# A change to a kernel

A Trainium2 kernel in raw Bass. Each change is traced through the code before it is run; then its result is given, and at the end why.

## The inputs

From the reference program:

~~~python
kernel_name = 'mk_xattn_ffn_d2_seqx_r8_d050d2'
~~~

The reference program's inputs, by name, type and shape:

~~~text
x: float32 [16, 128, 128]
ctx_1024: float32 [16, 128, 128]
fside_BxSx4_0: float32 [16, 128, 4]
L0_xattn_Wq: float32 [1024, 128]
L0_xattn_bq: float32 [1024]
L0_xattn_Wk: float32 [1024, 128]
L0_xattn_bk: float32 [1024]
L0_xattn_Wv: float32 [1024, 128]
L0_xattn_bv: float32 [1024]
L0_xattn_Wo: float32 [128, 1024]
L0_xattn_bo: float32 [128]
L0_xattn_Wg: float32 [16, 8]
L0_xattn_bg: float32 [16]
L0_ffn_w1: float32 [512, 128]
L0_ffn_b1: float32 [512]
L0_ffn_w2: float32 [128, 512]
L0_ffn_b2: float32 [128]
L1_xattn_igate_kernel: float32 [384, 8]
L1_xattn_igate_bias: float32 [8]
L1_xattn_fgate_kernel: float32 [384, 8]
L1_xattn_fgate_bias: float32 [8]
L1_ffn_router_w: float32 [128, 16]
L1_ffn_gate_w: float32 [16, 128, 64]
L1_ffn_up_w: float32 [16, 128, 64]
L1_ffn_down_w: float32 [16, 64, 128]
L1_ffn_shared_gate_w: float32 [128, 128]
L1_ffn_shared_up_w: float32 [128, 128]
L1_ffn_shared_down_w: float32 [128, 128]
~~~

## The kernel

This version passes the check below. Parts that the changes do not touch are left out, as marked.

~~~python
from contextlib import ExitStack
import math
import concourse.bass as bass
from concourse import mybir
F32 = mybir.dt.float32
BF16 = mybir.dt.bfloat16
F16 = mybir.dt.float16
ALU = mybir.AluOpType
ACT = mybir.ActivationFunctionType
AX = mybir.AxisListType
P = 128
B = 16
# ... lines 13 to 16 left out
HG = 4
# ... lines 18 to 28 left out
E1 = 16
FX = 64
EC = E1 * FX // P
# ... lines 32 to 42 left out
NSPLIT = 3
def after(eng, sem, value):
    if isinstance(value, int) and value <= 0:
        return
    eng.wait_ge(sem, value)
# ... lines 48 to 53 left out
    def add(self, ins):
        self.n += 1
        ins.then_inc(self.sem, 1)
    def sync(self):
        self.eng.wait_ge(self.sem, self.n)
    def then(self, ins):
        self.add(ins)
        self.sync()
# ... lines 62 to 72 left out
def build(nc, T, out, stage):
    ctx = ExitStack()
    with ctx:
        def sb(name, shape, dt=F32, where=ctx):
            return where.enter_context(nc.sbuf_tensor(name, shape, dt))
# ... lines 78 to 81 left out
        identb = sb("identb", [P, P], BF16)
# ... lines 83 to 85 left out
        steps = dict(dve=Order(ctx.enter_context(nc.semaphore("dve_order"))),
                     pool=Order(ctx.enter_context(nc.semaphore("pool_order"))),
                     asked=ctx.enter_context(nc.semaphore("sqrt_asked")),
                     shift=sb("ln_shift", [P, B]),
                     shift_ready=ctx.enter_context(nc.semaphore("ln_shift_ready")),
                     dve_xn=ctx.enter_context(nc.semaphore("dve_xn")),
                     act_xn=ctx.enter_context(nc.semaphore("act_xn")),
                     given=ctx.enter_context(nc.semaphore("sqrt_given")),
                     spent=[])
        later = dict(
# ... lines 96 to 104 left out
            rw=sb("rw", [P, E1]),
            moe_w2=sb("moe_w2", [P, 3, 2, NC, P], F16),
            rw2=sb("rw2", [P, 2, E1], F16),
            rowmax=sb("rowmax", [P, B, 1]),
            gk=sb("gk", [P, 3, 2, H1]),
            gb=sb("gb", [P, 2, H1]),
            gate_in=ctx.enter_context(nc.semaphore("gate_in")),
            ffn_in=ctx.enter_context(nc.semaphore("ffn_in")),
            moe_in=ctx.enter_context(nc.semaphore("moe_in")),
# ... lines 114 to 119 stand in the diff
        with for_attention:
            attention_phases(nc, T, sb, for_attention, x_sb, ctx_sb, ctxT2, ident, identb, bnst, mv, rstd,
                             later, steps)
        for name, shape, dt in (("order_i", [P, E1], mybir.dt.int32), ("desc", [P, E1], F32),
                                ("coefT", [P, B, P], BF16), ("spread", [P, EC, 2, FX], BF16)):
            later[name] = sb(name, shape, dt)
        with ExitStack() as for_mlstm:
            ahead = dict(
# ... lines 128 to 131 left out
                kS_in=for_mlstm.enter_context(nc.semaphore("ml_kS_in")),
                rows_set=for_mlstm.enter_context(nc.semaphore("ml_rows_set")),
            )
            if stage >= 2:
                with ExitStack() as scope:
                    ffn_phase(nc, T, sb, scope, x_sb, ctx_sb, ctxT2, ident, identb, bnst, mv, rstd, steps, later,
                              ahead)
            if stage >= 3:
                with ExitStack() as scope:
                    mlstm_phase(nc, T, sb, scope, x_sb, ctx_sb, ctxT2, ident, identb, bnst, mv, rstd, steps, later,
                                ahead)
        if stage >= 4:
            with ExitStack() as scope:
                moe_phase(nc, sb, scope, x_sb, ident, identb, bnst, mv, rstd, steps, later, out)
        else:
            s_out = ctx.enter_context(nc.semaphore("s_out"))
# ... lines 148 to 152 left out
def attention_phases(nc, T, sb, scope, x_sb, ctx_sb, ctxT2, ident, identb, bnst, mv, rstd, later, steps):
# ... lines 154 to 173 left out
    with ExitStack() as prep:
        prepare_phase(nc, T, sb, prep, x_sb, ctx_sb, ctxT2, ident, identb, bnst, mv, rstd, steps, **buf)
    with ExitStack() as loop:
        attention_loop(nc, T, sb, loop, x_sb, ctxT2, identb, ident, bnst, mv, later, steps, **buf)
def prepare_phase(nc, T, sb, scope, x_sb, ctx_sb, ctxT2, ident, identb, bnst, mv, rstd, steps,
# ... lines 179 to 255 left out
    def flat(a):
        return a.rearrange("p g m -> p (g m)")
# ... lines 258 to 263 left out
    def columns_of_places():
        return place[:, :, 0:2].unsqueeze(3).to_broadcast([P, B, 2, GN])
    def spun_bank(c):
        return psB[:, c % 4].rearrange("p (j h) m -> p j (h m)", j=2)
    with nc.Block() as block:
# ... lines 269 to 277 left out
        def _(act):
# ... lines 279 to 283 left out
            nc.scalar.copy(half_of_kinds(0), columns_of_places()).then_inc(kinds_ready, 1)
            def beta_out(t):
                act.wait_ge(beta_psum, t + 1)
                nc.scalar.copy(beta[:, 4 * t:4 * t + 4], psB[:, t]).then_inc(beta_ready, 1)
# ... lines 288 to 306 left out
            def spun_high(c):
# ... lines 308 to 310 left out
                nc.scalar.copy(spun_hi[:, c % 4], psB[:, c % 4].rearrange("p a m -> p (a m)")
# ... lines 312 to 337 left out
            nc.scalar.copy(spin_hi[:], angle[:]).then_inc(spin_hi_ready, 1)
            nc.scalar.preload_act_table(ACT.Exp)
            act.wait_ge(wave_ready, 1)
            nc.scalar.copy(emb2[:, 0, 0], wave[:, 0]).then_inc(emb_hi, 1)
# ... lines 342 to 348 left out
        def _(pool):
# ... lines 350 to 352 left out
            order.add(g.memset(identb[:], 0.0))
# ... lines 354 to 356 left out
            g.affine_select(out=identb[:], in_=identb[:], compare_op=ALU.not_equal, fill=1.0,
# ... lines 358 to 363 left out
            pool.dma_start(bo_in[:], T["L0_xattn_bo"].rearrange("(o n) -> o n", o=1)
                           .to_broadcast([P, P])).then_inc(bias_in, 16)
# ... lines 366 to 371 left out
            order.then(g.tensor_tensor(kron[:], wgp[:].unsqueeze(2).to_broadcast([P, H0, GN]),
                                       delta32[:].unsqueeze(1).to_broadcast([P, H0, GN]), ALU.mult))
            order.then(g.tensor_copy(kron2[:, 0], kron[:]))
            order.add(g.tensor_tensor(kron2[:, 1], kron[:], kron2[:, 0], ALU.subtract))
            pool.wait_ge(lnshift_ready, 1)
            for t in range(4):
                b = 4 * t + 2
                g.tensor_scalar(xn[:, b], x_sb[:, b], mv[:, b, 0:1], rstd[:, b:b + 1],
                                ALU.subtract, ALU.mult).then_inc(xn_pool, 1)
            pool.wait_ge(mix2_ready, 1)
            g.tensor_tensor(mixer[:], mix2[:].unsqueeze(2).to_broadcast([P, H0, HALF, TERMS]),
                            batch8[:].unsqueeze(1).unsqueeze(3).to_broadcast([P, H0, HALF, TERMS]),
                            ALU.mult).then_inc(mixer_ready, 1)
            pool.wait_ge(emb_hi, 1)
            order.add(g.tensor_tensor(emb2[:, 0, 1], wave[:, 0], emb2[:, 0, 0], ALU.subtract))
            pool.wait_ge(spin2_ready, 1)
            order.add(g.tensor_tensor(spin[:].rearrange("p (j q) m -> p j q m", j=2),
                                      spin2[:].rearrange("p (j m) -> p j m", j=2).unsqueeze(2)
                                      .to_broadcast([P, 2, HALF, P]),
                                      batch8[:].unsqueeze(1).unsqueeze(3).to_broadcast([P, 2, HALF, P]), ALU.mult))
        @block.vector
        def _(dve):
# ... lines 394 to 399 left out
            v.tensor_copy(repeat[:].rearrange("p g (k n) -> p g k n", n=GN),
                          ident[:].rearrange("p (g n) -> p g n", n=GN).unsqueeze(2)
                          .to_broadcast([P, NG, NG, GN])).then_inc(repeat_ready, 1)
            dve.wait_ge(box_in, 16)
            order.add(v.tensor_tensor(place[:, :, 0:2], box[:, :, 0:2], box[:, :, 2:4], ALU.add))
            order.add(v.tensor_tensor(place[:, :, 2:4], box[:, :, 2:4], box[:, :, 0:2], ALU.subtract))
# ... lines 406 to 414 left out
            for part in range(NSPLIT):
                order.add(v.tensor_copy(sizes[:, :, 4 * part:4 * part + 4].rearrange("p b (t d) -> p b t d", d=2),
                                        area[:].unsqueeze(3).to_broadcast([P, B, 2, 2])))
            order.sync()
            v.engine_nop().then_inc(sizes_ready, 1)
            order.add(v.tensor_reduce(wave4[:], term[:, 0:12].rearrange("p (a f) -> p f a", a=NSPLIT),
# ... lines 421 to 428 left out
            for a, kind in enumerate((6, 2)):
                order.add(v.tensor_copy(wide[:, a, 0:12].rearrange("h (n t d) -> h n t d", n=NSPLIT, d=2),
                                        wgh[:, kind:kind + 2].unsqueeze(1).unsqueeze(3)
                                        .to_broadcast([H0, NSPLIT, 2, 2])))
            order.add(v.tensor_copy(wide[:, 0, 12:14], wgh[:, 8:9].to_broadcast([H0, 2])))
            for k in range(2):
                order.add(v.tensor_copy(wgk[:, 2 * k:2 * k + 2], wgh[:, 4 * k:4 * k + 2].unsqueeze(2)
                                        .to_broadcast([H0, 2, GN])))
            order.sync()
            v.tensor_copy(wider[:], wide[:].unsqueeze(2).to_broadcast([H0, 2, HALF, TERMS])
# ... lines 439 to 441 left out
            order.then(v.tensor_tensor(picked[:], picks, kind2[:].unsqueeze(1).to_broadcast([P, NG * B * 2, 2]),
# ... lines 443 to 452 left out
            for b in range(2):
                for g in range(NG):
                    order.add(v.tensor_scalar(arg[:, b, g], beta[:, b], alpha[:, b, g:g + 1], gamma[:, b, g:g + 1],
                                              ALU.subtract, ALU.mult))
# ... lines 457 to 472 left out
            order.add(v.tensor_tensor(less_mix[:], less_mix[:], term[:, 13:14], ALU.subtract))
# ... lines 474 to 483 left out
            def low_half(n):
                dve.wait_ge(hi_ready, n + 1)
                hi, lo, up = halves(n)
                v.scalar_tensor_tensor(out=lo, in0=psT[:, n % 3], scalar=up, in1=hi, op0=ALU.mult,
                                       op1=ALU.subtract).then_inc(lo_ready, 1)
# ... lines 489 to 496 left out
            v.scalar_tensor_tensor(out=flat(mix2[:]), in0=flat(mix_hi[:]), scalar=less_mix[:, 0:1],
                                   in1=flat(mix[:, 0]), op0=ALU.mult, op1=ALU.add).then_inc(mix2_ready, 1)
# ... lines 499 to 506 left out
            v.scalar_tensor_tensor(out=rounds[:], in0=rounds[:], scalar=ROUND, in1=turned[:], op0=ALU.subtract,
                                   op1=ALU.subtract).then_inc(rounds_ready, 1)
# ... lines 509 to 513 left out
            v.scalar_tensor_tensor(out=flat(whole[:].rearrange("p b g m -> p (b g) m")),
                                   in0=flat(whole[:].rearrange("p b g m -> p (b g) m")), scalar=ROUND,
                                   in1=flat(turns[:].rearrange("p b g m -> p (b g) m")), op0=ALU.subtract,
                                   op1=ALU.subtract).then_inc(frac_ready, 1)
            for t in range(4):
                for b in range(4 * t, 4 * t + XN_DVE):
                    v.tensor_scalar(xn[:, b], x_sb[:, b], mv[:, b, 0:1], rstd[:, b:b + 1],
                                    ALU.subtract, ALU.mult).then_inc(xn_dve, 1)
# ... lines 522 to 626 left out
def attention_loop(nc, T, sb, scope, x_sb, ctxT2, identb, ident, bnst, mv, later, steps,
                   xT2, wT2, woT, kron2, spin, spun, biasT, bo_row, beta, alpha, gamma, least2,
                   arg, turns, whole, wave, emb2, vx2):
    def sem(name):
        return scope.enter_context(nc.semaphore(name))
# ... lines 632 to 634 left out
    prob = sb("prob", [P, 2, HG, P], F32, scope)
# ... lines 636 to 640 left out
    def bank(name):
        return scope.enter_context(nc.psum_tensor(name, [P, HG, P], F32))
# ... lines 643 to 669 left out
    def flat(a):
        return a.rearrange("p g m -> p (g m)")
    def pair_flat(a):
        return a.rearrange("p b g m -> p (b g m)")
    with nc.Block() as block:
# ... lines 675 to 691 left out
        def _(pool):
            nc.clear_and_free_semaphores(steps["spent"])
            def gated():
                pool.sem_inc(pool_gate, 1)
            def low_emb(g, par):
                pool.wait_ge(emb_hi, g)
                gated()
                nc.gpsimd.tensor_tensor(emb2[:, par, 1], wave[:, par], emb2[:, par, 0],
                                        ALU.subtract).then_inc(emb_lo_odd if par else emb_lo_even, 2)
            def low_gprob(b, u):
                pool.wait_ge(gphi_ready, UN * b + u + 1)
                gated()
                nc.gpsimd.tensor_tensor(gprob2[:, u % 2, 1], gprob[:, u % 2], gprob2[:, u % 2, 0],
                                        ALU.subtract).then_inc(gplo_ready, 1)
            def add_bias(t):
                rows = x_sb[:, 4 * t:4 * t + 4]
# ... lines 708 to 720 left out
        def _(pe):
            mm_ = nc.tensor.matmul
# ... lines 723 to 873 left out
        def _(act):
# ... lines 875 to 886 left out
            def attT_out(b, half, frm):
                act.wait_ge(attT_psum, 2 * b + half + 1)
                after(act, op_psum, b)
                nc.scalar.copy(attT[:, 4 * half:4 * half + 4], aux[frm][:]).then_inc(attT_ready, 1)
            def gprob_hi(b, u):
                act.wait_ge(gprob_ready, UN * b + u + 1)
                after(act, pv_psum, UN * b + u - 1)
                nc.scalar.copy(gprob2[:, u % 2, 0], gprob[:, u % 2]).then_inc(gphi_ready, 1)
# ... lines 895 to 908 left out
            def high_emb(g, par):
                after(act, wave_ready, g - 1)
                after(act, geo_psum, UN * (g - 1))
                nc.scalar.copy(emb2[:, par, 0], wave[:, par]).then_inc(emb_hi, 1)
# ... lines 913 to 962 left out
        def _(dve):
# ... lines 964 to 988 left out
            def v_lo(b, par, half):
                dve.wait_ge(vhi_ready, 2 * b + half + 1)
                v.tensor_tensor(vx2[:, par, 1, 8 * half:8 * half + 8, 0:DK],
                                aux[half][:].rearrange("p a m -> p (a m)").rearrange("p (h e) -> p h e", e=DK),
                                vx2[:, par, 0, 8 * half:8 * half + 8, 0:DK], ALU.subtract).then_inc(v_ready, 1)
# ... lines 994 to 1016 left out
            def fraction(g, par):
                dve.wait_ge(whole_ready, g - 1)
                dve.wait_ge(turns_ready, g - 1)
                v.scalar_tensor_tensor(out=flat(whole[:, par]), in0=flat(whole[:, par]), scalar=ROUND,
                                       in1=flat(turns[:, par]), op0=ALU.subtract,
                                       op1=ALU.subtract).then_inc(frac_ready, 1)
# ... lines 1023 to 1108 left out
def layernorm_all(v, steps, count, order, dve, first, bnst, mv, rstd, eps=LN_EPS):
# ... lines 1110 to 1117 left out
def dve_normalises(v, steps, t, xn, x_sb, mv, rstd):
    for b in range(4 * t, 4 * t + 4 - ACT_XN):
        v.tensor_scalar(xn[:, b], x_sb[:, b], mv[:, b, 0:1], rstd[:, b:b + 1],
                        ALU.subtract, ALU.mult).then_inc(steps["dve_xn"], 1)
# ... lines 1122 to 1131 left out
def stack_part(eng, dest, halves, place, part, sem, chunks=range(GH1)):
    for c in chunks:
        for a in range(2):
            row = HW1 * (2 * c + a)
            at = 64 * a + HW1 * place
            eng.dma_start(dest[at:at + HW1, c], halves[row:row + HW1, part]).then_inc(sem, 16)
def ffn_phase(nc, T, sb, scope, x_sb, ctx_sb, ctxT2, ident, identb, bnst, mv, rstd, steps, later, ahead):
    TG = 4
    NT = B // TG
    BY_ACT = (2, 2, 2, FC)
    def sem(name):
        return scope.enter_context(nc.semaphore(name))
# ... lines 1144 to 1163 left out
    psY = [scope.enter_context(nc.psum_tensor(f"psFY{i}", [P, TG * P], F32)) for i in range(2)]
# ... lines 1165 to 1174 left out
    with nc.Block() as block:
        @block.sync
        def _(sp):
            gk, gb, w_in = later["gk"], later["gb"], later["gate_in"]
            for k, name in enumerate(("L1_xattn_igate", "L1_xattn_fgate")):
                with nc.allow_non_contiguous_dma(reason="small gate weights, once"):
                    sp.dma_start(gk[:, :, k], T[name + "_kernel"].rearrange("(s p) h -> p s h", p=P)).then_inc(w_in, 16)
                sp.dma_start(gb[:, k], T[name + "_bias"].rearrange("(o h) -> o h", o=1)
                             .to_broadcast([P, H1])).then_inc(w_in, 16)
# ... lines 1184 to 1192 left out
        def _(act):
# ... lines 1194 to 1196 left out
            nc.scalar.copy(q1T[:], psW[:, :, 0:P]).then_inc(qT_ready, 1)
            act_normalises(nc, act, steps, 1, xn, x_sb, rstd)
            act.wait_ge(qT_psum, 2)
            nc.scalar.copy(q2T[:], psW[:, :, 0:P]).then_inc(qT_ready, 1)
# ... lines 1201 to 1220 left out
            for t in range(NT):
# ... lines 1222 to 1224 left out
                nc.scalar.activation(xf[:, t % 2], psY[t % 2][:], ACT.Identity, bias=sc2[:, 1:2],
# ... lines 1226 to 1229 left out
            nc.scalar.copy(ahead["v2"][:, 0, :, :, 0:HW1], ctx_sb[:].rearrange("p b (h e) -> p b h e", h=H1))
        @block.vector
        def _(dve):
# ... lines 1233 to 1244 left out
            order.then(v.tensor_tensor(rowmax, rowmax, mv[:, :, 0], ALU.subtract))
# ... lines 1246 to 1251 left out
            def quant_bias(bias, sc, rc):
# ... lines 1253 to 1255 left out
                order.then(v.tensor_scalar(bias, bias, ROUND, None, ALU.subtract))
                order.then(v.tensor_tensor(bias, bias, sc, ALU.mult))
            for t in range(NT):
                dve.wait_ge(xf_ready, t + 1)
                order.then(v.tensor_scalar(xf[:, t % 2], xf[:, t % 2], 255.0, ROUND, ALU.min, ALU.add))
                v.tensor_scalar(xq[:, TG * t:TG * t + TG].rearrange("p b d -> p (b d)"), xf[:, t % 2], ROUND,
                                None, ALU.subtract).then_inc(xq_ready, 1)
# ... lines 1263 to 1275 left out
            def whole(t):
                order.sync()
                dve.wait_ge(hr_ready, sum(BY_ACT[:t + 1]))
                v.tensor_scalar(hq[:, t], hid[:, t], ROUND, 255.0, ALU.subtract, ALU.min).then_inc(hq_ready, 1)
# ... lines 1280 to 1304 left out
        def _(pe):
            mm_ = nc.tensor.matmul
            def widest(k):
                pe.wait_ge(top_ready, k + 1)
                mm_(psR[:], top[:, k:k + 1].to_broadcast([P, P]), ident[:], start=True,
                    stop=True).then_inc(top_psum, 1)
            for k, q in enumerate((q1, q2)):
# ... lines 1312 to 1314 left out
                for c in range(FC):
                    mm = nc.tensor.transpose(psW[:, c, 0:P], q[:, c], identb[:])
# ... lines 1317 to 1327 left out
            for t in range(NT):
                pe.wait_ge(xq_ready, t + 1)
                for c in range(FC):
# ... lines 1331 to 1333 left out
                    mm_(psH[n % 2][:], q1T[:, c], xq[:, TG * t:TG * t + TG], start=True,
                        stop=True).then_inc(h_psum, 1)
            widest(1)
            def second(t):
# ... lines 1338 to 1340 left out
                for c in range(FC):
                    mm = mm_(psY[t % 2][:], q2T[:, c], hq[:, t, c], start=(c == 0), stop=(c == FC - 1))
# ... lines 1343 to 1355 left out
def mlstm_phase(nc, T, sb, scope, x_sb, ctx_sb, ctxT2, ident, identb, bnst, mv, rstd, steps, later, ahead):
# ... lines 1357 to 1362 left out
    def sem(name):
        return scope.enter_context(nc.semaphore(name))
# ... lines 1365 to 1378 left out
    peak3 = sb("peak3", [P, NSPLIT, P], BF16, scope)
    gain3 = sb("gain3", [P, NSPLIT, P], BF16, scope)
# ... lines 1381 to 1399 left out
    with ExitStack() as prep, nc.Block() as block:
# ... lines 1401 to 1412 left out
        def _(sp):
# ... lines 1414 to 1416 left out
            sp.wait_ge(parts_ready, NSPLIT)
            sp.wait_ge(ahead["rows_set"], 2)
            for part in range(NSPLIT):
                sp.dma_start(rows_of(rowX, part), peak3[:, part]).then_inc(peak_in, 16)
        @block.gpsimd
        def _(pool):
# ... lines 1423 to 1434 left out
            order.then(g.tensor_tensor(gain_left[:], gain[:], gain3[:, 0], ALU.subtract))
            order.then(g.tensor_copy(gain3[:, 1], gain_left[:]))
            order.then(g.tensor_tensor(gain_left[:], gain_left[:], gain3[:, 1], ALU.subtract))
            g.tensor_copy(gain3[:, 2], gain_left[:]).then_inc(gain_parts, 1)
        @block.scalar
        def _(act):
# ... lines 1441 to 1444 left out
            for t in range(4):
                act.wait_ge(qT_psum, t + 1)
                nc.scalar.copy(qT2[:, 0, 4 * t:4 * t + 4], psT[t % 2][:]).then_inc(qhi_ready, 1)
# ... lines 1448 to 1459 left out
            for part in range(NSPLIT):
                act.dma_start(rows_of(rowW, NSPLIT + part), gain3[:, part]).then_inc(gain_in, 16)
        @block.vector
        def _(dve):
# ... lines 1464 to 1468 left out
            v.scalar_tensor_tensor(out=gk2[:, 1], in0=flat_gk, scalar=W_UP, in1=gk2[:, 0], op0=ALU.mult,
                                   op1=ALU.subtract).then_inc(gk_ready, 1)
# ... lines 1471 to 1477 left out
            for t in range(4):
                dve.wait_ge(qhi_ready, t + 1)
                v.tensor_tensor(qT2[:, 1, 4 * t:4 * t + 4], psT[t % 2][:], qT2[:, 0, 4 * t:4 * t + 4],
                                ALU.subtract).then_inc(qlo_ready, 1)
            dve.wait_ge(gate_psum, 1)
            for k in range(2):
                for odd in range(2):
                    v.scalar_tensor_tensor(out=gates[:, k, odd].rearrange("p r j c -> p c (r j)"),
                                           in0=psI[:, HALF * odd:HALF * odd + HALF, k].rearrange("p c r j -> p c (r j)"),
                                           scalar=1.0 / W_UP, in1=gb_turned[:, k].unsqueeze(1).to_broadcast([P, HALF, H1]),
# ... lines 1488 to 1493 left out
            order.then(v.tensor_tensor(low[:], low[:], soft[:], ALU.subtract))
            order.then(v.tensor_tensor_scan(csum[:], ones[:], low[:], 0.0, ALU.mult, ALU.add))
            v.tensor_tensor(gain[:], psF[:, 0], csum[:], ALU.subtract).then_inc(gain_ready, 1)
# ... lines 1497 to 1500 left out
            for part in range(NSPLIT):
                v.tensor_copy(peak3[:, part], peak[:]).then_inc(parts_ready, 1)
                dve.wait_ge(parts_ready, part + 1)
                if part < NSPLIT - 1:
                    order.then(v.tensor_tensor(peak[:], peak[:], peak3[:, part], ALU.subtract))
        @block.tensor
        def _(pe):
            mm_ = nc.tensor.matmul
            def gate_products(b, s, src):
                for x_part, w_part in PARTS:
                    mm = mm_(psI[:, place(b)], src[:, x_part, b],
# ... lines 1512 to 1536 left out
    with ExitStack() as loop, nc.Block() as block:
# ... lines 1538 to 1545 left out
        def flat(a):
            return a.rearrange("p j n -> p (j n)")
        @block.gpsimd
        def _(pool):
            order = steps["pool"].on(pool)
            made_at = (2, 4, 6, 8, 10)
            order.add(nc.gpsimd.tensor_tensor(v2[:, 1, :, :, 0:HW1], ctx_sb[:].rearrange("p b (h e) -> p b h e", h=H1),
                                              v2[:, 0, :, :, 0:HW1], ALU.subtract))
            def routing_constants(b):
                spread, order_i = later["spread"], later["order_i"]
                if b == made_at[0]:
# ... lines 1557 to 1564 stand in the diff
                    order.then(nc.gpsimd.affine_select(out=spread[:], in_=spread[:], compare_op=ALU.not_equal,
# ... lines 1566 to 1572 stand in the diff
                    nc.gpsimd.tensor_tensor(cmat2[:, b % 3, 1, g], cmat[:, b % 2, g], cmat2[:, b % 3, 0, g],
                                            ALU.subtract).then_inc(clo_ready, 1)
                routing_constants(b)
            for t in range(4):
                bs = slice(4 * t, 4 * t + 4)
                pool.wait_ge(y_ready, t + 1)
                nc.gpsimd.tensor_tensor(x_sb[:, bs], x_sb[:, bs], xn[:, bs], ALU.add).then_inc(x_ready, 1)
        @block.tensor
        def _(pe):
            mm_ = nc.tensor.matmul
            def exponents(b):
                for g in range(G):
                    n = G * b + g
                    after(pe, d_ready, n - RING + 1)
                    mm_(psA[n % RING][:], identb[:], future[:].unsqueeze(1).to_broadcast([P, GH, P]), start=True,
                        stop=False, skip_group_check=True)
                if b == 0:
                    pe.wait_ge(peak_in, 16 * NSPLIT)
                    pe.wait_ge(gain_in, 16 * NSPLIT)
                for j in range(GH):
                    for g in range(G):
                        at = 32 * (2 * (b % 2) + g)
                        mm = mm_(psA[(G * b + g) % RING][:, j], rowW[at:at + 2 * NSPLIT, j, b // 2],
                                 rowX[at:at + 2 * NSPLIT, j, b // 2], start=False, stop=(j == GH - 1),
# ... lines 1597 to 1599 left out
            def scores(b):
                after(pe, c_ready, G * b + 1 - RING + 1)
                for j in range(GH):
                    for g in range(G):
                        at = 64 * g
                        mm = mm_(psS[(G * b + g) % RING][:, j], kS[at:at + STACK, j, b], qS[at:at + STACK, j, b],
# ... lines 1606 to 1608 left out
            def values(b):
                pe.wait_ge(clo_ready, G * b + G)
                after(pe, n_ready, b - 1)
                for h in range(H1):
                    for c_part, v_part in PARTS:
                        mm = mm_(psN[b % 2][:, h], cmat2[:, b % 3, c_part, h % 2, h // 2], v2[:, v_part, b, h],
# ... lines 1615 to 1628 left out
        def _(act):
            def decays(b):
                for g in range(G):
                    n = G * b + g
                    act.wait_ge(a_psum, n + 1)
                    after(act, c_ready, n - G + 1)
                    nc.scalar.activation(decay[:, g], psA[n % RING][:], ACT.Exp).then_inc(d_ready, 1)
            def high(b, g):
                act.wait_ge(c_ready, G * b + g + 1)
                after(act, n_psum, b - 2)
                nc.scalar.copy(cmat2[:, b % 3, 0, g], cmat[:, b % 2, g]).then_inc(chi_ready, 1)
            def sums(b):
                act.wait_ge(n_psum, b + 1)
                nc.scalar.copy(num[:, b], psN[b % 2][:]).then_inc(n_ready, 1)
# ... lines 1643 to 1653 left out
        def _(dve):
            v = nc.vector
            def weigh(b, g):
# ... lines 1657 to 1659 left out
                after(dve, clo_ready, n - 2 * G + 1)
                v.scalar_tensor_tensor(out=flat(cmat[:, b % 2, g]), in0=flat(psS[n % RING][:]), scalar=HW1 ** -0.5,
                                       in1=flat(decay[:, g]), op0=ALU.mult, op1=ALU.mult).then_inc(c_ready, 1)
            def squares(b):
                par = b % 2
                dve.wait_ge(n_ready, b + 1)
                after(dve, ms_ready, b - 1)
# ... lines 1667 to 1671 left out
            def low_weights(n):
                raw, hi, lo = expert_halves(later)[n]
                dve.wait_ge(later["moe_hi"], n + 1)
                v.scalar_tensor_tensor(out=lo, in0=raw, scalar=W_UP, in1=hi, op0=ALU.mult,
                                       op1=ALU.subtract).then_inc(later["moe_lo"], 1)
# ... lines 1677 to 1710 left out
            for t in range(4):
                bs = slice(4 * t, 4 * t + 4)
                v.tensor_tensor(xn[:, bs].rearrange("p b (h e) -> p b h e", h=H1), num[:, bs, :, 0:HW1],
                                factor[:, bs].unsqueeze(3).to_broadcast([P, 4, H1, HW1]),
# ... lines 1715 to 1720 left out
def moe_phase(nc, sb, scope, x_sb, ident, identb, bnst, mv, rstd, steps, later, out):
    TG = 4
    NT = B // TG
    K3 = NSPLIT * E1
    RING = 4
    BANKS = 2
# ... lines 1727 to 1729 left out
    def sem(name):
        return scope.enter_context(nc.semaphore(name))
    w2 = later["moe_w2"]
    rw2 = later["rw2"]
    desc, coefT, spread, const_ready = (later[k] for k in ("desc", "coefT", "spread", "moe_const"))
    xn = sb("xn4", [P, B, P], F32, scope)
    xT2 = sb("xTe2", [P, 2, B, P], F16, scope)
    prob = sb("prob4", [P, B, E1], F32, scope)
    best = sb("best", [P, B], F32, scope)
# ... lines 1739 to 1745 stand in the diff
    inter2 = sb("inter2", [P, RING, 2, TG * P], F16, scope)
    sh_g = sb("sh_g", [P, NT, TG * P], F32, scope)
    sh_u = sb("sh_u", [P, NT, TG * P], F32, scope)
    sh_inter = sb("sh_inter", [P, NT, TG * P], F32, scope)
    sh_inter2 = sb("sh_inter2", [P, NT, 2, TG * P], F16, scope)
    psG = [scope.enter_context(nc.psum_tensor(f"psEG{i}", [P, TG * P], F32)) for i in range(BANKS)]
    psU = [scope.enter_context(nc.psum_tensor(f"psEU{i}", [P, TG * P], F32)) for i in range(BANKS)]
    psC = [scope.enter_context(nc.psum_tensor(f"psEC{i}", [P, TG * P], F32)) for i in range(BANKS)]
    psY = [scope.enter_context(nc.psum_tensor(f"psEY{i}", [P, TG, P], F32)) for i in range(2)]
    psR = psC[0][:, 0:B * E1].rearrange("p (b e) -> p b e", b=B)
# ... lines 1756 to 1758 left out
    coef_ready, coef_psum, coefT_ready = sem("moe_coef_ready"), sem("moe_coef_psum"), sem("moe_coefT_ready")
    sh_read, sh_made, sh_hi, sh_lo = (sem(n) for n in ("moe_sh_read", "moe_sh_made", "moe_sh_hi", "moe_sh_lo"))
    gu_psum, g_ready, prod_ready, c_psum, inter_ready, hi_ready, lo_ready, down_done, y_ready, stored = (
        sem(n) for n in ("moe_gu_psum", "moe_g_ready", "moe_prod_ready", "moe_c_psum", "moe_inter_ready",
                         "moe_hi_ready", "moe_lo_ready", "moe_down_done", "moe_y_ready", "moe_stored"))
# ... lines 1764 to 1770 stand in the diff
    def flat(a):
        return a.rearrange("p b d -> p (b d)")
    with nc.Block() as block:
        @block.sync
        def _(sp):
# ... lines 1776 to 1781 left out
        def _(pool):
# ... lines 1783 to 1785 left out
            def shared_low(t):
                pool.wait_ge(sh_hi, t + 1)
                nc.gpsimd.tensor_tensor(sh_inter2[:, t, 1], sh_inter[:, t], sh_inter2[:, t, 0],
                                        ALU.subtract).then_inc(sh_lo, 1)
            def low(n):
                ring = n % RING
                pool.wait_ge(hi_ready, n + 1)
                nc.gpsimd.tensor_tensor(inter2[:, ring, 1], inter[:, ring], inter2[:, ring, 0],
                                        ALU.subtract).then_inc(lo_ready, 1)
# ... lines 1795 to 1806 left out
        def _(act):
# ... lines 1808 to 1811 left out
            for t in range(NT):
                act.wait_ge(xT_psum, t + 1)
                nc.scalar.copy(xT2[:, 0, TG * t:TG * t + TG], turned(t)).then_inc(xhi_ready, 1)
            act.wait_ge(shifted, 1)
            nc.scalar.activation(prob[:], rest[:], ACT.Exp, scale=1.0 / W_UP).then_inc(exp_ready, 1)
            nc.scalar.preload_act_table(ACT.Silu)
            def shared(t):
                act.wait_ge(gu_psum, t + 1)
                nc.scalar.activation(sh_g[:, t], psG[t % BANKS][:], ACT.Silu, scale=1.0 / W_UP)
                nc.scalar.copy(sh_u[:, t], psU[t % BANKS][:]).then_inc(sh_read, 1)
            def shared_high(t):
                act.wait_ge(sh_made, t + 1)
# ... lines 1824 to 1830 stand in the diff
                nc.scalar.activation(act_g[:, n % RING], psG[n % BANKS][:], ACT.Silu,
                                     scale=1.0 / W_UP).then_inc(g_ready, 1)
            def high(n):
                act.wait_ge(inter_ready, n + 1)
                if n >= RING:
                    act.wait_ge(down_done, downs(n - RING))
                nc.scalar.copy(inter2[:, n % RING, 0], inter[:, n % RING]).then_inc(hi_ready, 1)
            for t in range(NT):
                shared(t)
            for n in range(BANKS):
# ... lines 1841 to 1846 left out
            for n in range(EC * NT):
                t, e = divmod(n, EC)
                if n >= BANKS:
                    gate(n)
                if n:
                    high(n - 1)
                if t < NT - 1 and e == SHARED_AT + 2:
                    shared_high(t + 1)
            high(EC * NT - 1)
        @block.vector
# ... lines 1857 to 1862 stand in the diff
            for t in range(NT):
                dve.wait_ge(xhi_ready, t + 1)
                v.tensor_tensor(xT2[:, 1, TG * t:TG * t + TG], turned(t), xT2[:, 0, TG * t:TG * t + TG],
                                ALU.subtract).then_inc(xlo_ready, 1)
            wide = [P, B, E1]
            def over(col):
                return col[:].unsqueeze(2).to_broadcast(wide)
            dve.wait_ge(r_psum, 1)
# ... lines 1871 to 1877 stand in the diff
                                                      in0=pick[:, 0].rearrange("p b e -> p (b e)"), scalar=-1e30,
                                                      in1=rest[:].rearrange("p b e -> p (b e)"),
                                                      op0=ALU.mult, op1=ALU.add))
                    order.then(v.tensor_reduce(best[:], key[:], AX.X, ALU.max))
                    order.then(v.tensor_tensor(key[:], key[:], over(best), ALU.is_equal))
                else:
                    order.then(v.tensor_scalar(key[:], rest[:], 0.0, None, ALU.is_equal))
                order.then(v.tensor_tensor(key[:], key[:], desc[:].unsqueeze(1).to_broadcast(wide), ALU.mult))
                order.then(v.tensor_reduce(best[:], key[:], AX.X, ALU.max))
                order.then(v.tensor_tensor(pick[:, k], key[:], over(best), ALU.is_equal))
            dve.wait_ge(exp_ready, 1)
            order.add(v.tensor_reduce(best[:], prob[:], AX.X, ALU.add))
            order.then(v.tensor_tensor(pick[:, 0], pick[:, 0], pick[:, 1], ALU.add))
            order.add(v.tensor_tensor(prob[:], prob[:], pick[:, 0], ALU.mult))
# ... lines 1892 to 1900 stand in the diff
                xs = flat(x_sb[:, TG * t:TG * t + TG])
                v.scalar_tensor_tensor(out=xs, in0=flat(psY[t % 2][:]), scalar=W_UP ** -2, in1=xs,
                                       op0=ALU.mult, op1=ALU.add).then_inc(y_ready, 1)
            for n in range(EC * NT):
                t, e = divmod(n, EC)
                dve.wait_ge(g_ready, n + 1)
                v.tensor_tensor(prod[:, n % RING], act_g[:, n % RING], psU[n % BANKS][:],
# ... lines 1908 to 1911 left out
                dve.wait_ge(c_psum, n + 1)
                after(dve, lo_ready, n - RING + 1)
                v.tensor_tensor(inter[:, n % RING], prod[:, n % RING], psC[n % BANKS][:],
                                ALU.mult).then_inc(inter_ready, 1)
            dve.wait_ge(lo_ready, EC * NT - 2)
            for n in (EC * NT - 2, EC * NT - 1):
                dve.wait_ge(hi_ready, n + 1)
                v.tensor_tensor(inter2[:, n % RING, 1], inter[:, n % RING], inter2[:, n % RING, 0],
                                ALU.subtract).then_inc(lo_ready, 1)
            residual(NT - 1)
        @block.tensor
        def _(pe):
            mm_ = nc.tensor.matmul
# ... lines 1925 to 1932 left out
            for b in range(B):
                for x_part, w_part in PARTS:
                    mm = mm_(psR[:, b], xT2[:, x_part, b], rw2[:, w_part], start=(b == 0 and x_part + w_part == 0),
                             stop=(b == B - 1 and x_part == 1), skip_group_check=True)
            mm.then_inc(r_psum, 1)
            def products(e, t, bank):
                for kind, banks in ((0, psG), (1, psU)):
                    for w_part, x_part in PARTS:
                        mm = mm_(banks[bank][:], w2[:, kind, w_part, e], xT2[:, x_part, TG * t:TG * t + TG],
                                 start=(w_part + x_part == 0), stop=(w_part == 1))
                mm.then_inc(gu_psum, 1)
            def down(t, e, halves, begin, end):
                for j in range(TG):
                    for i_part, w_part in PARTS:
                        mm = mm_(psY[t % 2][:, j], halves[:, i_part, j * P:(j + 1) * P], w2[:, 2, w_part, e],
# ... lines 1948 to 1950 left out
            def shared(t):
                after(pe, sh_read, t - BANKS + 1)
                products(NC - 1, t, t % BANKS)
            def shared_down(t):
                pe.wait_ge(sh_lo, t + 1)
                if t == 0:
                    pe.wait_ge(coefT_ready, NT)
                if t < NT - 1:
                    after(pe, y_ready, t - 1)
                down(t, NC - 1, sh_inter2[:, t], t < NT - 1, False)
            def routed(n):
                if n < BANKS:
                    pe.wait_ge(sh_read, NT + n - BANKS + 1)
                else:
                    pe.wait_ge(prod_ready, n - BANKS + 1)
                products(n % EC, n // EC, n % BANKS)
            def coefficients(n):
# ... lines 1968 to 1976 stand in the diff
                    after(pe, y_ready, t - 1)
                pe.wait_ge(lo_ready, n + 1)
                down(t, e, inter2[:, n % RING], t == NT - 1 and e == 0, e == EC - 1)
# ... lines 1980 to 1986 stand in the diff
            for n in range(BANKS):
                routed(n)
# ... lines 1989 to 2008 stand in the diff
                routed_down(n)
_INS = ['x', 'ctx_1024', 'fside_BxSx4_0', 'L0_xattn_Wq', 'L0_xattn_bq', 'L0_xattn_Wk', 'L0_xattn_bk',
        'L0_xattn_Wv', 'L0_xattn_bv', 'L0_xattn_Wo', 'L0_xattn_bo', 'L0_xattn_Wg', 'L0_xattn_bg',
        'L0_ffn_w1', 'L0_ffn_b1', 'L0_ffn_w2', 'L0_ffn_b2', 'L1_xattn_igate_kernel', 'L1_xattn_igate_bias',
        'L1_xattn_fgate_kernel', 'L1_xattn_fgate_bias', 'L1_ffn_router_w', 'L1_ffn_gate_w', 'L1_ffn_up_w',
# ... lines 2014 to 2031 left out
~~~

## The check

Each version is built for the chip and then run in the instruction-level simulator with its race detector on. The run must end, and the outputs must be finite and agree with the reference within bounds. A version can fail by a data race, a semaphore race, a deadlock, NaN or inf, wrong values, a read of memory that it has not written, or a refusal by the build. The simulator fills memory that was never written with NaN and refuses most reads of bytes that still belong to an earlier tile.

## Change 1, to the kernel above

~~~diff
--- before.py
+++ after.py
@@ -114,6 +114,7 @@
             moe_hi=ctx.enter_context(nc.semaphore("moe_hi")),
             moe_lo=ctx.enter_context(nc.semaphore("moe_lo")),
             moe_const=ctx.enter_context(nc.semaphore("moe_const")),
+            spread_in=ctx.enter_context(nc.semaphore("moe_spread_in")),
             q_ready=ctx.enter_context(nc.semaphore("ffn_q_ready")),
         )
         for_attention = ExitStack()
@@ -1557,8 +1558,6 @@
                     order.add(nc.gpsimd.iota(order_i[:], pattern=[[-1, E1]], base=E1, channel_multiplier=0))
                     order.add(nc.gpsimd.memset(spread[:], 0.0))
                 if b == made_at[1]:
-                    order.add(nc.gpsimd.memset(later["coefT"][:], 0.0))
-                    order.sync()
                     nc.gpsimd.tensor_copy(later["desc"][:], order_i[:]).then_inc(later["moe_const"], 1)
                 if b in made_at[2:]:
                     part = made_at.index(b) - 2
@@ -1566,7 +1565,9 @@
                                                        fill=1.0, base=-E1 * part,
                                                        pattern=[[-2, EC], [-1, 2], [0, FX]], channel_multiplier=1))
                 if b == made_at[-1]:
-                    pool.sem_inc(later["moe_const"], 1)
+                    order.sync()
+                    pool.dma_start(spread[P // 2:P // 2 + NSPLIT * E1], spread[0:NSPLIT * E1]
+                                   ).then_inc(later["spread_in"], 16)
             for b in range(B):
                 for g in range(G):
                     pool.wait_ge(chi_ready, G * b + g + 1)
@@ -1739,7 +1740,7 @@
     key = sb("key", [P, B, E1], F32, scope)
     pick = sb("pick", [P, 2, B, E1], F32, scope)
     rest = sb("rest", [P, B, E1], F32, scope)
-    coef3 = sb("coef3", [P, B, NSPLIT, E1], BF16, scope)
+    coef3 = sb("coef3", [P, B, 2, NSPLIT + 1, E1], BF16, scope)
     act_g = sb("act_g", [P, RING, TG * P], F32, scope)
     prod = sb("prod", [P, RING, TG * P], F32, scope)
     inter = sb("inter", [P, RING, TG * P], F32, scope)
@@ -1764,7 +1765,7 @@
     def turned(t):
         return psG[t % 2][:].rearrange("p (b d) -> p b d", b=TG)
     def coef_bank(t):
-        return flat(psY[1 - t % 2][:]).bitcast(BF16)[0:K3, TG * P * (t // 2):TG * P * (t // 2) + TG * P]
+        return flat(psY[1 - t % 2][:]).bitcast(BF16)[:, TG * P * (t // 2):TG * P * (t // 2) + TG * P]
     def downs(n):
         t, e = divmod(n, EC)
         return (EC + 1) * t + e + (2 if t < NT - 1 or e >= EC - 2 else 1)
@@ -1824,7 +1825,7 @@
                 nc.scalar.copy(sh_inter2[:, t, 0], sh_inter[:, t]).then_inc(sh_hi, 1)
             def coefT_out(t):
                 act.wait_ge(coef_psum, t + 1)
-                nc.scalar.copy(flat(coefT[0:K3, TG * t:TG * t + TG]), coef_bank(t)).then_inc(coefT_ready, 1)
+                nc.scalar.copy(flat(coefT[:, TG * t:TG * t + TG]), coef_bank(t)).then_inc(coefT_ready, 1)
             def gate(n):
                 act.wait_ge(gu_psum, NT + n + 1)
                 after(act, prod_ready, n - RING + 1)
@@ -1857,6 +1858,7 @@
         def _(dve):
             v = nc.vector
             order = steps["dve"].on(dve)
+            order.add(v.memset(coef3[:, :, :, NSPLIT], 0.0))
             layernorm_all(v, steps, 5, order, dve, B - TG, bnst, mv, rstd)
             for t in range(NT):
                 dve_normalises(v, steps, t, xn, x_sb, mv, rstd)
@@ -1871,7 +1873,7 @@
             order.then(v.tensor_reduce(best[:], psR, AX.X, ALU.max))
             order.then(v.tensor_tensor(rest[:], psR, over(best), ALU.subtract))
             dve.sem_inc(shifted, 1)
-            dve.wait_ge(const_ready, 2)
+            dve.wait_ge(const_ready, 1)
             for k in range(2):
                 if k:
                     order.then(v.scalar_tensor_tensor(out=key[:].rearrange("p b e -> p (b e)"),
@@ -1892,9 +1894,9 @@
             order.then(v.reciprocal(best[:], best[:]))
             order.then(v.tensor_tensor(prob[:], prob[:], over(best), ALU.mult))
             for part in range(NSPLIT):
-                order.then(v.tensor_copy(coef3[:, :, part], prob[:]))
+                order.then(v.tensor_copy(coef3[:, :, :, part], prob[:].unsqueeze(2).to_broadcast([P, B, 2, E1])))
                 if part < NSPLIT - 1:
-                    order.then(v.tensor_tensor(prob[:], prob[:], coef3[:, :, part], ALU.subtract))
+                    order.then(v.tensor_tensor(prob[:], prob[:], coef3[:, :, 0, part], ALU.subtract))
             v.engine_nop().then_inc(coef_ready, 1)
             def residual(t):
                 dve.wait_ge(down_done, (EC + 1) * (t + 1))
@@ -1968,9 +1970,11 @@
                 t, e = divmod(n, EC)
                 if e == 0:
                     pe.wait_ge(coefT_ready, t + 1)
-                after(pe, inter_ready, n - BANKS + 1)
-                mm_(psC[n % BANKS][:], spread[:, e].rearrange("k a f -> k (a f)"), coefT[:, TG * t:TG * t + TG],
-                    start=True, stop=True).then_inc(c_psum, 1)
+                after(pe, inter_ready, n)
+                for z in range(BANKS):
+                    rows = slice(z * P // 2, z * P // 2 + K3)
+                    mm_(psC[(n + z) % BANKS][:], spread[rows, e + z].rearrange("k a f -> k (a f)"),
+                        coefT[rows, TG * t:TG * t + TG], start=True, stop=True).then_inc(c_psum, 1)
             def routed_down(n):
                 t, e = divmod(n, EC)
                 if e == 0:
@@ -1980,7 +1984,7 @@
             def turn_coefficients(t):
                 for j in range(TG):
                     mm = nc.tensor.transpose(coef_bank(t)[:, P * j:P * j + P],
-                                             coef3[:, TG * t + j].rearrange("p k e -> p (k e)"), identb[:])
+                                             coef3[:, TG * t + j].rearrange("p z k e -> p (z k e)"), identb[:])
                 mm.then_inc(coef_psum, 1)
             for t in range(NT):
                 shared(t)
@@ -1989,20 +1993,21 @@
             pe.wait_ge(coef_ready, 1)
             turn_coefficients(0)
             turn_coefficients(1)
-            pe.wait_ge(const_ready, 2)
-            for n in range(BANKS):
-                coefficients(n)
+            pe.wait_ge(const_ready, 1)
+            pe.wait_ge(later["spread_in"], 16)
+            coefficients(0)
             for t in (2, 3):
                 pe.wait_ge(coefT_ready, t - 1)
                 turn_coefficients(t)
             for n in range(EC * NT):
                 if n >= BANKS:
                     routed(n)
-                    coefficients(n)
                 if n >= LAG:
                     if (n - LAG) % EC == 0 and n - LAG < EC * (NT - 1):
                         shared_down((n - LAG) // EC)
                     routed_down(n - LAG)
+                if n >= BANKS and n % BANKS == 0:
+                    coefficients(n)
             for n in range(EC * NT - LAG, EC * NT):
                 if n == EC * NT - 2:
                     shared_down(NT - 1)
~~~

### Trace

1. The hunks in order.
 - A new semaphore `spread_in` joins `later`.
 - In the mLSTM Pool stream, at `made_at[1]`, the memset of `coefT` and the `order.sync()` after it go. The `desc` copy stays.
 - At `made_at[-1]`, `sem_inc(moe_const)` becomes a sync and a Pool DMA from spread rows 0..47 to rows 64..111.
 - `coef3` grows to [P, 16, 2, 4, 16] BF16. `coef_bank` and `coefT_out` now cover 128 partitions.
 - DVE gains a memset of the pad plane of `coef3`. `const_ready` waits drop from 2 to 1. The split copies write both z copies.
 - `coefficients(n)` issues two matmuls, rows 0..47 and 64..111, into both psC banks after `inter_ready` n.
 - The transpose takes (z k e). `coefficients` runs once before the loop, then at each even n after `routed_down`.

2. Layout. `coef3[:, b]` flattened gives column z*64 + k*16 + e, 128 columns, so the transpose fills 128 partitions. Rows 0..47 and 64..111 hold the three parts. `affine_select` puts 1 where p - 16*part - 2e - a = 0, that is, row 16*part + expert, and the DMA repeats this at +64. For z = 1 the stationary is `spread[64:112, e + 1]`. With n even, e is 0, 2, 4 or 6, so e + 1 is at most 7. Values agree.

3. Operand legality. Both matmul operands start at partition 0 or 64 with 48 rows, inside a 64-row tile. Output is 512 fp32, one bank. For n even, z = 0 always writes psC[0] and z = 1 always psC[1]. The two row tiles therefore never share a bank; the Trainium skill warns of a collision when different row tiles do.

4. Does the unread pad carry NaN? `v.memset(coef3[:, :, :, NSPLIT], 0.0)` writes k = 3 of both z, and later `order.then` calls wait for it before `coef_ready`. All 128 columns are written before the transpose. All of `coefT` is then written by `coefT_out`, so the removed `coefT` memset leaves no unwritten row. `coef3` grows from 1536 to 4096 bytes per partition; the SBUF total cannot be formed from the printed lines.

5. `coef_bank` for t = 0 and 2 is the two halves of psY[1], and for t = 1 and 3 those of psY[0]. The waits `coefT_ready, t - 1` before t = 2 and 3 keep the PE off a half-read bank: t = 2 needs 1, t = 3 needs 2. That holds with 128 partitions too.

6. psC reuse. `after(pe, inter_ready, n)`: n = 0 no wait; n = 2 needs 2, so inter 0 and 1 have read both banks; n = 30 needs 30. `c_psum` reaches n + 2 after each pair, and DVE waits n + 1. The printed waits order every read.

7. Can the later placement deadlock? `inter(n-1)` needs `c_psum` n, given by `coefficients(n-2)`, and prod(n-1), fed by `routed(n-1)`. `routed_down(n-LAG)` needs lo of n-LAG; coefficients already issued reach n-1 for even n and n for odd n, so any LAG of at least 1 is served. `coefficients(30)` covers 31. A residual on DVE is gated by PE progress no further along than before: reaching `routed_down` in trip k formerly needed inter(k-2), now at most inter(k-2). The value of LAG and DVE lines 1908 to 1911 are left out; nothing printed closes a cycle.

8. Semaphore counts. `moe_const` has one printed increment, on the `desc` copy, and both waits ask for 1. `spread_in` gets 16 from one DMA, and the PE waits 16. The DMA follows `order.sync()`, so all affine writes are complete, and its source and destination rows are disjoint.

9. The removed `order.sync()` at `made_at[1]`. At b = 2: `order.add(nc.gpsimd.iota(order_i[:] ...))` and `order.add(nc.gpsimd.memset(spread[:], 0.0))`; `add` only increments. At b = 4 the stream now goes directly to `nc.gpsimd.tensor_copy(later["desc"][:], order_i[:])`. Before, the sync waited for the count that included the iota. Does another wait cover it?

10. Pool waits between are `chi_ready` for b = 3 and b = 4. `high(4, g)` follows `c_ready` for (4, g). `weigh(4, g)` has `after(dve, clo_ready, n - 2 * G + 1)`, with n = 4G + g, which gives 2G + g + 1: clo of b = 2. These products precede the iota on Pool, since `routing_constants(2)` is called after the g loop of b = 2. `high` also waits `n_psum` 2, that is values 0 and 1, needing clo only through b = 1. Nothing printed makes b = 4 wait on a Pool completion after the iota. The PE and DVE loop orders are partly left out, but a three-deep `cmat2` with that `n_psum` distance suggests values(3) trails.

11. Does Pool order itself? The Trainium skill says consecutive Pool instructions are not a barrier between Q7 cores: completion gates only what waits on the semaphore. Iota and copy touch the same partitions, so each core reads its own writes, which the skill treats as less dangerous on silicon. The check tests for ordering, however, and this kernel syncs every printed Pool read-after-write chain, such as `kron`, `gain_left` and `affine_select`, through `Order`.

12. The sibling pair, the spread memset at b = 2 and the affine at b = 6, also lost that sync. There `weigh(6)` waits clo of b = 4, issued after the memset, so a later Pool completion does stand between. That pair is weaker evidence than `order_i`.

13. Weighing. Layout, banks, counts and progress close on printed lines. The remaining fault is `order_i`: written by the iota, read by the `desc` copy, with no wait between that proves completion. The forecast is a data race reported on `order_i`; a pass remains possible if the detector takes same-partition Pool work as ordered, or if the left-out loop order supplies the wait.

Verdict before the run: it fails with a data race (chance of passing: 37 in 100).

### Result

The version failed with a data race.

~~~text
RaceCondition: Single-core race (core 0)
READ(order_i) without proper synchronization with prior op WRITE(order_i) which is Pool instruction #140, but this READ is only synchronized with Pool instructions through #139.
Prior Instruction I-5415 :  PL Iota out=[dt.int32@order_i_set:[[16, 128], [1, 16]]] pattern=[[-1, 16]] base=16 channel_multiplier=0  update:S[pool_order]++1
Current Instruction I-5425 :  PL TensorCopy out=[dt.float32@desc_set:[[16, 128], [1, 16]]] in=[dt.int32@order_i_set:[[16, 128], [1, 16]]]  update:S[moe_const]++1
~~~

## Trying a fix

Steps 9 to 11 found this: I-5415, the iota writing `order_i` as Pool instruction #140, increments `pool_order`, yet I-5425, the `desc` copy, is synchronized only through #139. The deleted `order.sync()` supplied that wait; it must return, whereas the `coefT` memset need not.

~~~diff
--- before.py
+++ after.py
@@ -1559,4 +1559,5 @@
                     order.add(nc.gpsimd.memset(spread[:], 0.0))
                 if b == made_at[1]:
+                    order.sync()
                     nc.gpsimd.tensor_copy(later["desc"][:], order_i[:]).then_inc(later["moe_const"], 1)
                 if b in made_at[2:]:
~~~

The restored wait covers the iota and the `spread` memset, both counted earlier on Pool, so the copy and the later `affine_select` calls are ordered and no cycle arises. No count or space total changes. The risk is a second fault in the expert phase, which the first run may not have reached: the paired row tiles, the wider transposes, or the moved `coefficients` with the unseen LAG. Their printed waits close, so a pass is likelier. Chance of passing: 82 in 100.

The patched version passed the check.

The run confirms that the restored `order.sync()` removes the race and that the rest of the change passes; the patched version was not run on a chip. The patch cures the fault, and the same wait also covers the `spread` memset before the first `affine_select`. It gives up only the removal of that one sync; the `coefT` memset stays out. The forecast left a risk on the unseen `LAG`, which the pass settles for the check.

## Why change 1 failed

The rule comes from the message: a Pool read needs proof that the earlier Pool write completed, and queue order does not count as proof. Before the change `order.sync()` gave that proof, since it waits for every Pool instruction counted so far.

On a chip harm is unclear. Both operands start at partition 0, so each core reads what it wrote itself. The Trainium skill's GPSIMD page reports stale reads for partitions that a different core wrote, and does not settle this pair. Not run on a chip.

The trace in hindsight. The forecast before the first run was right. Steps 9 and 10 decided it: the lost sync, then `clo_ready` reaching only b = 2.

Step 11 is false where it says "treats as less dangerous on silicon": the page restricts its warning to a different core's writes and ranks nothing. Its "syncs every printed Pool read-after-write chain" can describe only the kernel before the change. In the changed version no `Order` wait stands between the `spread` memset and the first affine; the wait on clo of b = 4 in step 12 orders that pair instead.

Step 10's "suggests values(3) trails" is a guess. Step 7 rested on the left-out `LAG` and DVE lines, step 4 on an unformed space total. The patched version settles both for the check, and the message settles step 13's doubt about same-partition work.

To carry over. When a removed instruction takes an `order.sync()` with it, list every earlier instruction that the sync covered, not only the `order.add` calls, and find, for each later access that conflicts with one of them, on Pool or on another engine, another wait or an explicit drain that reaches at least that earlier instruction.
